# A change to a kernel

A Trainium2 kernel in raw Bass. Each change is traced through the code before it is run; then its result is given, and at the end why.

## The inputs

The reference program's inputs, by name, type and shape:

~~~text
L0_attn_x: float32 [1, 2048, 128]
L0_attn_W_q: float32 [128, 1024]
L0_attn_W_k: float32 [128, 1024]
L0_attn_W_v: float32 [128, 1024]
L0_attn_W_o: float32 [1024, 128]
L0_ffn_router_w: float32 [8, 128]
L0_ffn_expert_bias: float32 [8]
L0_ffn_w1: float32 [8, 256, 128]
L0_ffn_w3: float32 [8, 256, 128]
L0_ffn_w2: float32 [8, 128, 256]
L0_ffn_sw1: float32 [2, 256, 128]
L0_ffn_sw3: float32 [2, 256, 128]
L0_ffn_sw2: float32 [2, 128, 256]
L1_attn_A_log: float32 [128, 16]
L1_attn_W_delta: float32 [128, 128]
L1_attn_W_B: float32 [128, 16]
L1_attn_W_C: float32 [128, 16]
L1_attn_ln_gamma: float32 [128]
L1_attn_ln_beta: float32 [128]
L1_attn_W_ctx: float32 [128, 128]
L1_attn_context_scale: float32 []
L1_attn_W_imp: float32 [128, 128]
L1_ffn_Wr: float32 [128, 8]
L1_ffn_W1: float32 [8, 128, 512]
L1_ffn_b1: float32 [8, 512]
L1_ffn_W2: float32 [8, 512, 128]
L1_ffn_b2: float32 [8, 128]
~~~

## The kernel

This version passes the check below. Parts that the changes do not touch are left out, as marked.

~~~python
from contextlib import ExitStack
import concourse.bass as bass
from concourse import mybir
P = 128
D = 128
T = 2048
NT = T // P
GT = 4
G = GT * P
NG = NT // GT
H, DK = 16, 64
NP = H // 2
E0, NSH, HID = 8, 2, 256
NS = 16
LAG = 3
RS = 4
E1, FF = 8, 512
NF = FF // P
EPS = 1e-5
EULER = 2.718281828459045
ARENA = 20480
F32 = mybir.dt.float32
# ... lines 23 to 25 left out
ALU = mybir.AluOpType
ACT = mybir.ActivationFunctionType
AX = mybir.AxisListType
STAGE1 = ("q0", "q1", "k0", "k1", "v0", "v1", "kt0", "kt1", "a0", "a1", "a2", "a3")
JOBS = ("w0", "w1", "q0", "q1", "b0", "b1", "b2", "b3", "k0", "k1", "wt0", "wt1",
        "v0", "v1", "kt0", "kt1", "o0", "o1", "a0", "a1", "a2", "a3", "y")
RING = 6
def bank_of(job):
    return JOBS.index(job) % RING
def use_of(slot, job, last=NT):
    b = bank_of(job)
    mine = [j for j in JOBS if bank_of(j) == b]
    first = [j for j in mine if j in STAGE1]
    if isinstance(slot, int) and slot == 0:
        return first.index(job) + 1
    if isinstance(slot, int) and slot == last:
        mine_last = [j for j in mine if j not in STAGE1]
        return len(first) + (last - 1) * len(mine) + mine_last.index(job) + 1
    return (slot - 1) * len(mine) + (len(first) + mine.index(job) + 1)
class Steps:
    def __init__(self, eng, sem, base=0):
        self.eng, self.sem, self.base, self.n = eng, sem, base, 0
    def mark(self, ins):
        ins.then_inc(self.sem, 1)
        self.n += 1
    def wait(self):
        self.eng.wait_ge(self.sem, self.base + self.n)
def sandwich(nc, a, out):
    with ExitStack() as ctx:
        def sb(name, shape, dt=F32):
            return ctx.enter_context(nc.sbuf_tensor(name, shape, dt))
        def sem(name):
            return ctx.enter_context(nc.semaphore(name))
        bank = [ctx.enter_context(nc.psum_tensor(f"bank{i}", [P, G], F32)) for i in range(8)]
# ... lines 60 to 63 left out
        neg_half = sb("neg_half", [P, NT])
# ... lines 65 to 68 left out
        xT = sb("xT", [P, T])
# ... lines 70 to 77 left out
        r_val = sb("r_val", [P, GT, D])
# ... lines 79 to 93 left out
        bias = sb("bias", [P, NT, E0])
# ... lines 95 to 101 left out
        W_delta = sb("W_delta", [P, D])
        W_BC3 = sb("W_BC3", [P, 96])
# ... lines 104 to 109 left out
        state = sb("state", [P, NS])
        y_stats = sb("y_stats", [P, GT, 6])
        y_mv = sb("y_mv", [P, GT, 2])
        y_var = sb("y_var", [P, GT])
        y_rstd, y_bias = sb("y_rstd", [P, NG, GT]), sb("y_bias", [P, NG, GT])
        t_rstd, t_bias = sb("t_rstd", [P, NG, GT]), sb("t_bias", [P, NG, GT])
        wait_slot = sb("wait_slot", [P, 1])
        bc = sb("bc", [96, T], BF16)
        bc_mid = sb("bc_mid", [96, G], BF16)
        Wr = sb("Wr", [P, E1])
        b1s = sb("b1s", [P, 2, NF])
        b2s = sb("b2s", [1, 2 * D])
        pooled = sb("pooled", [P, 2])
        pool_part = sb("pool_part", [P, NG])
        lg = sb("lg", [1, 8])
        top8 = sb("top8", [1, 8])
        idx8 = sb("idx8", [1, 8], U32)
        dif = sb("dif", [1, 4])
        wrow = sb("wrow", [1, 2])
        wts = sb("wts", [P, 2])
        attention_only = ExitStack()
        arena = attention_only.enter_context(nc.sbuf_tensor("arena", [P, ARENA], F32))
        at = [0]
        def part(n):
            at[0] += n
            assert at[0] <= ARENA
            return arena[:, at[0] - n:at[0]]
# ... lines 137 to 150 left out
        def mx(name, shape, dt=F32):
            return mixture_only.enter_context(nc.sbuf_tensor(name, shape, dt))
# ... lines 153 to 161 left out
        arena = sb("arena_late", [P, ARENA])
        at[0] = 0
        delta, dx, y_T = [part(T) for _ in range(3)]
        drive = part(RS * G).rearrange("p (b t) -> p b t", b=RS)
        c_sb = part(RS * G).rearrange("p (b t) -> p b t", b=RS)
        hs = part(RS * G).rearrange("p (b t) -> p b t", b=RS)
        hc = part(RS * G).rearrange("p (b t) -> p b t", b=RS)
        at[0] -= RS * G
        soft = part(T)
        bc_rest = hs[0:96, 0, :]
        y_n, z_T, ctx_v = [arena[:, i * 2 * G:(i + 1) * 2 * G].rearrange("p (b t) -> p b t", b=2)
                           for i in range(3)]
        B_bank = (0, 1, 6, 7)
        delta_g = part(G)
        at[0] = 0
        w1s = part(2 * FF).rearrange("p (k f) -> p k f", k=2)
        w2s = part(2 * FF).rearrange("p (k d) -> p k d", k=2)
        w2w = part(2 * FF).rearrange("p (v d) -> p v d", v=2 * NF)
        hg = [part(G) for _ in range(2 * NF)]
# ... lines 181 to 187 left out
        ssm_in = sem("ssm_in")
# ... lines 189 to 193 left out
        xn_ready = sem("xn_ready")
        xT_filled = sem("xT_filled")
        xT_ready = sem("xT_ready")
# ... lines 197 to 216 left out
        ab_filled = sem("ab_filled")
        sil_ready = sem("sil_ready")
        hid_ready = sem("hid_ready")
        ye_filled = sem("ye_filled")
        acc_done = sem("acc_done")
        moe_step = sem("moe_step")
        expA_ready = sem("expA_ready")
        negA_ready = sem("negA_ready")
        zbc_filled = sem("zbc_filled")
        z_step = sem("z_step")
        zlog_ready = sem("zlog_ready")
        delta_ready = sem("delta_ready")
        dx_ready = sem("dx_ready")
        delta_copied = sem("delta_copied")
        head_step = sem("head_step")
        bc_ready = sem("bc_ready")
        B_filled, C_filled = sem("B_filled"), sem("C_filled")
        C_copied_out = sem("C_copied_out")
        decay_ready = sem("decay_ready")
# ... lines 236 to 278 left out
        def _(sp):
            def load_x(g):
                sp.dma_start(x[:, GT * g:GT * g + GT, :], x_dram[:, GT * g:GT * g + GT, :]).then_inc(x_in[g], 16)
# ... lines 282 to 290 left out
            sp.dma_start(routerT[:], a["routerT"]).then_inc(moe_in, 16)
            sp.dma_start(bias[:], a["bias"]).then_inc(moe_in, 16)
            sp.dma_start(rank[:], a["rank"]).then_inc(moe_in, 16)
            sp.dma_start(w1T[:, 0:E0], a["w1T"]).then_inc(moe_in, 16)
# ... lines 295 to 298 left out
            sp.dma_start(w2T[:, E0:], a["sw2T"]).then_inc(moe_in, 16)
            sp.dma_start(select[:], a["select"]).then_inc(ssm_in, 16)
            sp.dma_start(W_delta[:], a["W_delta"]).then_inc(ssm_in, 16)
            for c in range(3):
                sp.dma_start(W_BC3[:, 32 * c:32 * c + NS], a["W_B"]).then_inc(ssm_in, 16)
                sp.dma_start(W_BC3[:, 32 * c + NS:32 * c + 32], a["W_C"]).then_inc(ssm_in, 16)
            sp.dma_start(W_ctx[:], a["W_ctx"]).then_inc(ssm_in, 16)
            sp.dma_start(expA[:], a["A_log"]).then_inc(ssm_in, 16)
            sp.dma_start(gamma[:], a["gamma"]).then_inc(ssm_in, 16)
            sp.dma_start(beta[:], a["beta"]).then_inc(ssm_in, 16)
            sp.dma_start(ctx_scale[:], a["ctx_scale"]).then_inc(ssm_in, 16)
            sp.dma_start(Wr[:], a["Wr"]).then_inc(wr_in, 16)
            sp.wait_ge(idx_ready, 1)
# ... lines 312 to 341 left out
            def result_rstd(n, cols):
                pool.wait_ge(r_var_ready, n + 1)
                pool.tensor_tensor(r_rstd[:, 0:cols], r_var[:, 0:cols], neg_half[:, 0:cols],
                                   ALU.pow).then_inc(r_rstd_ready, 1)
            def next_rstd(n, cols):
                pool.wait_ge(m_var_ready, n + 1)
                pool.tensor_tensor(m_rstd[:, 0:cols], m_var[:, 0:cols], neg_half[:, 0:cols],
                                   ALU.pow).then_inc(m_rstd_ready, 1)
# ... lines 350 to 352 left out
            def lower_part(e):
                pool.wait_ge(w_hi_ready, e + 1)
                for full, hi, lo in ((w1T, w1_hi, w1_lo), (w3T, w3_hi, w3_lo)):
                    ins = pool.tensor_tensor(lo[:, e, :], full[:, e, :], hi[:, e, :].bitcast(F32), ALU.subtract)
                ins.then_inc(w_split_ready, 1)
# ... lines 358 to 369 left out
            def state_group(g):
                for n in range(NS):
                    step = g * NS + n
                    pool.wait_ge(scan_done, step + 1)
                    pool.tensor_tensor(state[:, n:n + 1], hs[:, n % RS, G - 1:G], ones[:, 0:1],
                                       ALU.mult).then_inc(state_saved, 1)
                    pool.wait_ge(C_copied_out, step + 1)
                    if not (isinstance(step, int) and step < RS):
                        pool.wait_ge(yacc_done, step - (RS - 1))
                    pool.tensor_tensor(hc[:, n % RS, :], hs[:, n % RS, :], c_sb[:, n % RS, :],
                                       ALU.mult).then_inc(hc_done, 1)
# ... lines 381 to 398 left out
        def _(pe):
            def input_transposes(layer, groups, after=None):
                for g in groups:
                    n = NG * layer + g
                    if layer == 0:
                        pe.wait_ge(xn_ready, g + 1)
                    else:
                        pe.wait_ge(xn_row_ready, GT * (g + 1))
                    if n >= 2:
                        pe.wait_ge(xT_ready, n - 1)
                    for k in range(GT):
                        last = pe.transpose(bank[6 + g % 2][:, k * P:(k + 1) * P], xn[:, GT * g + k, :], ident[:])
                    last.then_inc(xT_filled, 1)
                    if after and g:
                        after(g - 1)
                if after:
                    after(NG - 1)
# ... lines 416 to 419 left out
                def bank_free(job):
                    n = use_of(s, job)
                    if not (isinstance(n, int) and n == 1):
                        pe.wait_ge(drained[bank_of(job)], n - 1)
                def copied(slot, job):
                    pe.wait_ge(drained[bank_of(job)], use_of(slot, job))
                def done(job, ins):
                    ins.then_inc(filled[bank_of(job)], 1)
# ... lines 428 to 453 left out
                def state_update(target, keys, values, sem_done):
                    for p in range(NP):
                        for r in range(2):
                            h = 2 * p + r
                            ins = pe.matmul(target[DK * r:DK * r + DK, p * DK:(p + 1) * DK],
                                            keys[:, h * DK:(h + 1) * DK], values[:, h * DK:(h + 1) * DK],
                                            start=(not inter and p == 0), stop=True, skip_group_check=True)
                    ins.then_inc(sem_done, 1)
                def projection(job, w_sb):
                    bank_free(job)
                    for i in range(4):
                        p = 4 * int(job[-1]) + i
                        ins = pe.matmul(bank[bank_of(job)][:, i * P:(i + 1) * P], w_sb[:, p * P:(p + 1) * P],
                                        xt[now], start=True, stop=True)
                    done(job, ins)
                def wide_projection(job, w_hi, w_lo):
                    bank_free(job)
                    b = bank[bank_of(job)]
                    cols = slice(G * int(job[-1]), G * int(job[-1]) + G)
                    pe.matmul(b[:], xt_hi[:], w_hi[:, cols], start=True, stop=False)
                    pe.matmul(b[:], xt_hi[:], w_lo[:, cols], start=False, stop=False)
                    done(job, pe.matmul(b[:], xt_lo[:], w_hi[:, cols], start=False, stop=True))
                def scores(job, keys, queries):
                    for i in range(2):
                        p = 2 * int(job[-1]) + i
                        ins = pe.matmul(bank[bank_of(job)][:, i * 2 * P:(i + 1) * 2 * P], keys[:, p * P:(p + 1) * P],
                                        queries[:, p, :, :].rearrange("p r t -> p (r t)"), start=True, stop=True)
                    done(job, ins)
                def turn(job, src):
                    for i in range(4):
                        p = 4 * int(job[-1]) + i
                        ins = pe.transpose(bank[bank_of(job)][:, i * P:(i + 1) * P], src[:, p * P:(p + 1) * P], ident[:])
                    done(job, ins)
# ... lines 487 to 576 left out
                    attention_slot(i * 2 + (2 + u), u)
            attention_slot(NT, 0, last=True)
            def logits(g):
                pe.wait_ge(xT_ready, NG + g + 1)
                for t in range(GT * g, GT * g + GT):
                    ins = pe.matmul(bank[5][:, t * E0:(t + 1) * E0], xT[:, t * P:(t + 1) * P], routerT[:],
                                    start=True, stop=True)
                ins.then_inc(logit_filled, 1)
            pe.wait_ge(moe_in, 16 * 9)
            input_transposes(1, range(NG), logits)
            def expert_out(g, e):
                j = min(e, E0)
                b = bank[4 + j % 2]
                pe.wait_ge(hid_ready, g * 20 + (2 * e + 2))
                if isinstance(g, int) and g == 0 and e == 1:
                    pe.wait_ge(route_step, 1)
                if e <= E0 and not (isinstance(g, int) and g == 0 and j < 2):
                    pe.wait_ge(acc_done, g * (E0 + 1) + (j if j == 0 else j - 1))
                for k in range(GT):
                    for m in range(2):
                        ins = pe.matmul(b[:, k * P:(k + 1) * P], hid[:, e % 2, m, k * P:(k + 1) * P],
                                        w2T[:, e, m, :], start=(k == 0 and m == 0 and e <= E0), stop=(m == 1),
                                        skip_group_check=True)
                ins.then_inc(ye_filled, 1)
            def next_transposes(n):
                pe.wait_ge(xn_ready, n + (1 - NG))
                for k in range(GT):
                    ins = pe.transpose(bank[6][:, k * P:(k + 1) * P], xn[:, k, :], ident[:])
                ins.then_inc(xT_filled, 1)
            def expert_group(g):
                first = isinstance(g, int)
                for e in range(E0 + NSH):
                    for m in range(2):
                        if not (first and e == 0):
                            pe.wait_ge(hid_ready, g * 20 + (2 * e + m - 1))
                        elif m == 0:
                            pe.wait_ge(x_split_ready, 1)
                        if first and m == 0:
                            pe.wait_ge(w_split_ready, e + 1)
                        if m == 0 and not first:
                            pe.wait_ge(x_split_ready, NG)
                        part_m = slice(m * P, (m + 1) * P)
                        x_hi, x_lo = xT_hi[:, bass.ds(g * G, G)], xT_lo[:, bass.ds(g * G, G)]
                        for b, w_hi, w_lo in ((2 * m, w1_hi, w1_lo), (2 * m + 1, w3_hi, w3_lo)):
                            pe.matmul(bank[b][:], w_hi[:, e, part_m], x_hi, start=True, stop=False)
                            pe.matmul(bank[b][:], w_hi[:, e, part_m], x_lo, start=False, stop=False)
                            ins = pe.matmul(bank[b][:], w_lo[:, e, part_m], x_hi, start=False, stop=True)
                        ins.then_inc(ab_filled, 1)
                    if e:
                        expert_out(g, e - 1)
                    elif not first:
                        expert_out(g - 1, E0 + NSH - 1)
                    if e == 7 and not first:
                        next_transposes(g + (2 * NG - 1))
            expert_group(0)
            with pe.Fori(1, NG) as g:
                expert_group(g)
            expert_out(NG - 1, E0 + NSH - 1)
            next_transposes(3 * NG - 1)
            pe.wait_ge(ssm_in, 16 * 13)
            pe.wait_ge(acc_done, NG * (E0 + 1))
            for g in range(NG):
                pe.wait_ge(xT_ready, 2 * NG + g + 1 if g < 2 else 3 * NG)
                pe.matmul(bank[g][0:96, :], W_BC3[:], xT[:, g * G:(g + 1) * G], start=True, stop=True)
                pe.matmul(bank[4 + g][:], W_delta[:], xT[:, g * G:(g + 1) * G], start=True,
                          stop=True).then_inc(zbc_filled, 1)
            def y_sum(g, n):
                pe.wait_ge(hc_done, g * NS + (n + 1))
                if n == 0 and not isinstance(g, int):
                    pe.wait_ge(yT_ready, g)
                pe.matmul(bank[5][:], ident[:], hc[:, n % RS, :], start=(n == 0), stop=(n == NS - 1),
                          skip_group_check=True).then_inc(yacc_done, 1)
            def state_group(g):
                first = isinstance(g, int)
                for n in range(NS):
                    step = g * NS + n
                    if not (first and n < RS):
                        pe.wait_ge(drive_done, step - (RS - 1))
                    elif n == 0:
                        pe.wait_ge(bc_ready, NG)
                        pe.wait_ge(delta_ready, NG)
                    pe.matmul(bank[B_bank[n % RS]][:], select[:, n, :], bc[:, bass.ds(g * G, G)], start=True,
                              stop=True).then_inc(B_filled, 1)
                    if not (first and n == 0):
                        pe.wait_ge(C_copied_out, step)
                    pe.matmul(bank[2][:], select[:, NS + n, :], bc[:, bass.ds(g * G, G)], start=True,
                              stop=True).then_inc(C_filled, 1)
                    if n >= LAG:
                        y_sum(g, n - LAG)
                    elif not first:
                        y_sum(g - 1, NS - LAG + n)
# ... lines 668 to 672 left out
            def tail_in(g):
                pe.wait_ge(yT_ready, g + 1)
                if g >= 2:
                    pe.wait_ge(yn_ready, g - 1)
                for k in range(GT):
                    ins = pe.transpose(bank[g % 2][:, k * P:(k + 1) * P], y_T[:, g * G + k * P:g * G + (k + 1) * P],
                                       ident[:])
                ins.then_inc(ytok_filled, 1)
            tail_in(0)
            tail_in(1)
            for i in range(NG + 2):
# ... lines 684 to 693 left out
                if i >= 2:
                    o = i - 2
                    pe.wait_ge(xn_ready, 2 * NG + o + 1)
                    if o >= 2:
                        pe.wait_ge(xT_ready, 3 * NG + o - 1)
                    for k in range(GT):
                        ins = pe.transpose(bank[4 + o % 2][:, k * P:(k + 1) * P], xn[:, GT * o + k, :], ident[:])
# ... lines 701 to 718 left out
                def out_part(v):
                    pe.wait_ge(w2w_ready, v // NF + 1)
                    pe.wait_ge(gelu_done, g * (2 * NF) + (v + 4) + 1)
                    if v == 0:
                        pe.wait_ge(fv_ready, g + 1)
                    for k in range(GT):
                        ins = pe.matmul(bank[4][:, k * P:(k + 1) * P], hg[v][:, k * P:(k + 1) * P], w2w[:, v, :],
                                        start=(v == 0 and k == 0), stop=(v == 2 * NF - 1), skip_group_check=True)
                    ins.then_inc(yv_done, 1)
# ... lines 728 to 741 left out
        def _(act):
            def input_copies(layer, groups):
                for g in groups:
                    act.wait_ge(xT_filled, NG * layer + g + 1)
                    act.activation(xT[:, g * G:(g + 1) * G], bank[6 + g % 2][:], ACT.Copy).then_inc(xT_ready, 1)
            input_copies(0, [0])
            def tile_input(s, odd):
                act.wait_ge(xT_ready, 1 if isinstance(s, int) and s < GT else NG)
                act.activation(xt[odd], xT[:, s * P:(s + 1) * P] if isinstance(s, int) else xT[:, bass.ds(s * P, P)],
                               ACT.Copy).then_inc(xt_ready, 1)
            def attention_slot(s, odd, first=False, last=False):
                now = odd
                def copy(job, dst):
                    act.wait_ge(filled[bank_of(job)], use_of(s, job))
                    act.activation(dst, bank[bank_of(job)][:], ACT.Copy).then_inc(drained[bank_of(job)], 1)
                def copy_padded(job):
                    act.wait_ge(filled[bank_of(job)], use_of(s, job))
                    p = slice(4 * int(job[-1]), 4 * int(job[-1]) + 4)
                    act.activation(q_T[now][:, p.start * P:p.stop * P], bank[bank_of(job)][:], ACT.Copy)
                    for r in range(2):
                        half = slice(DK * r, DK * r + DK)
                        ins = act.activation(q_pad[now][half, p, r, :],
                                             bank[bank_of(job)][half, :].rearrange("p (n t) -> p n t", n=4), ACT.Copy)
                    ins.then_inc(drained[bank_of(job)], 1)
# ... lines 766 to 797 left out
            input_copies(1, range(NG))
            def next_copy(g):
                act.wait_ge(xT_filled, g + (2 * NG + 1))
                act.activation(wait_slot[:], neg_half[:, 0:1], ACT.Copy)
                dst = xT[:, g * G:(g + 1) * G] if isinstance(g, int) else xT[:, bass.ds(g * G, G)]
                act.activation(dst, bank[6][:], ACT.Copy).then_inc(xT_ready, 1)
            def expert_group(g):
                for e in range(E0 + NSH):
                    for m in range(2):
                        act.wait_ge(ab_filled, g * 20 + (2 * e + m + 1))
                        if not (isinstance(g, int) and e == 0):
                            act.wait_ge(hid_ready, g * 20 + (2 * e + m - 1))
                        act.activation(sil[:, m, :], bank[2 * m][:], ACT.Silu).then_inc(sil_ready, 1)
                    if e == 8 and not isinstance(g, int):
                        next_copy(g - 1)
            expert_group(0)
            with act.Fori(1, NG) as g:
                expert_group(g)
            next_copy(NG - 1)
            act.wait_ge(ssm_in, 16 * 13)
            act.activation(expA[:], expA[:], ACT.Exp).then_inc(expA_ready, 1)
            act.wait_ge(negA_ready, 1)
            for g in range(NG):
                act.wait_ge(zbc_filled, g + 1)
                act.activation(soft[:, g * G:(g + 1) * G], bank[4 + g][:], ACT.Abs).then_inc(z_step, 1)
            for g in range(NG):
                act.wait_ge(z_step, g + 1)
                act.activation(soft[:, g * G:(g + 1) * G], soft[:, g * G:(g + 1) * G], ACT.Exp,
                               scale=-1.0).then_inc(z_step, 1)
            for g in range(NG):
                act.wait_ge(z_step, NG + g + 1)
                act.activation(soft[:, g * G:(g + 1) * G], soft[:, g * G:(g + 1) * G], ACT.Ln,
                               bias=1.0).then_inc(zlog_ready, 1)
            def y_copy(g):
                act.wait_ge(yacc_done, g * NS + NS)
                act.activation(wait_slot[:], neg_half[:, 0:1], ACT.Copy)
                dst = y_T[:, g * G:(g + 1) * G] if isinstance(g, int) else y_T[:, bass.ds(g * G, G)]
                act.activation(dst, bank[5][:], ACT.Copy).then_inc(yT_ready, 1)
            act.wait_ge(delta_ready, NG)
            def state_group(g):
                first = isinstance(g, int)
                for n in range(NS):
                    step = g * NS + n
                    if n == 0:
                        if not first:
                            act.wait_ge(decay_ready, g * NS)
                            act.activation(wait_slot[:], neg_half[:, 0:1], ACT.Copy)
                        act.activation(delta_g, delta[:, bass.ds(g * G, G)], ACT.Copy).then_inc(delta_copied, 1)
                        act.wait_ge(delta_copied, g + 1)
                    act.wait_ge(C_filled, step + 1)
                    if not (first and n < RS):
                        act.wait_ge(hc_done, step - (RS - 1))
                    act.activation(c_sb[:, n % RS, :], bank[2][:], ACT.Copy).then_inc(C_copied_out, 1)
                    if not (first and n < 2):
                        act.wait_ge(scan_done, step - 1)
                    act.activation(bank[3 + n % 2][:], delta_g, ACT.Exp,
                                   scale=negA[:, n:n + 1]).then_inc(decay_ready, 1)
                    if n == LAG and not first:
                        y_copy(g - 1)
# ... lines 857 to 859 left out
            y_copy(NG - 1)
            def normed(dst, src, scale, bias):
                for k in range(GT):
                    ins = act.activation(dst(k), src(k), ACT.Identity, scale=scale[:, k:k + 1], bias=bias[:, k:k + 1])
                return ins
            for i in range(NG + 3):
                if 1 <= i <= NG:
# ... lines 867 to 870 left out
                    act.activation(ctx_v[:, o % 2, :], bank[6 + o % 2][:], ACT.Copy,
                                   scale=ctx_scale[:, 0:1]).then_inc(ctx_drained, 1)
                if i < NG:
                    act.wait_ge(y_bias_ready, i + 1)
# ... lines 875 to 882 left out
                if i < NG:
# ... lines 884 to 886 left out
                    act.activation(z_T[:, i % 2, :], bank[2 + i % 2][:], ACT.Identity, scale=gamma[:, 0:1],
                                   bias=beta[:, 0:1]).then_inc(zT_ready, 1)
                if i >= 3:
                    o = i - 3
                    act.wait_ge(xT_filled, 3 * NG + o + 1)
                    act.activation(xT[:, o * G:(o + 1) * G], bank[4 + o % 2][:], ACT.Copy,
                                   accum_out=pool_part[:, o:o + 1]).then_inc(xT_ready, 1)
            act.wait_ge(b1_in, 32)
            with act.Fori(0, NG) as g:
                for v in range(2 * NF):
                    act.wait_ge(hf_filled, g * (2 * NF) + (v + 1))
                    act.wait_ge(yv_done, g * (2 * NF) + v + 1)
                    act.activation(hg[v], bank[v % 4][:], ACT.Gelu,
                                   bias=b1s[:, v // NF, v % NF:v % NF + 1]).then_inc(gelu_done, 1)
        @block.vector
        def _(dve):
            n_steps = Steps(dve, n_step)
            def normalise(g):
                dve.wait_ge(n_rstd_ready, g + 1)
                for k in range(GT):
                    t = GT * g + k
                    ins = dve.tensor_scalar(xn[:, t, :], x[:, t, :], n_mv[:, t, 0:1], n_rstd[:, t:t + 1],
                                            ALU.subtract, ALU.mult)
                ins.then_inc(xn_ready, 1)
            def weight_split(w, hi, lo, done):
                kv_steps.mark(dve.tensor_copy(hi[:], w[:]))
                kv_steps.wait()
                dve.tensor_tensor(lo[:], w[:], hi[:].bitcast(F32), ALU.subtract).then_inc(done, 1)
            def tile_split(t):
                cols = xT[:, t * P:(t + 1) * P] if isinstance(t, int) else xT[:, bass.ds(t * P, P)]
                dve.tensor_copy(xt_hi[:], cols).then_inc(xt_step, 1)
                dve.wait_ge(xt_step, t + 1)
                dve.tensor_tensor(xt_lo[:], cols, xt_hi[:].bitcast(F32), ALU.subtract).then_inc(xt_split_ready, 1)
# ... lines 920 to 942 left out
            def row_stats(steps, srcs, stats, mv, var, var_ready):
                k_all = len(srcs)
                for k, src in enumerate(srcs):
                    ins = dve.bn_stats(stats[:, k, :], src)
                steps.mark(ins)
                steps.wait()
                dve.memset(var[:, 0:k_all], 0.0)
                for k in range(k_all):
                    ins = dve.bn_aggr(mv[:, k, :], stats[:, k, :])
                steps.mark(ins)
                steps.wait()
                dve.tensor_scalar(var[:, 0:k_all], mv[:, 0:k_all, 1], EPS, None, ALU.add).then_inc(var_ready, 1)
            def scaled(dsts, srcs, mv, rstd):
                for k, (dst, src) in enumerate(zip(dsts, srcs)):
                    ins = dve.tensor_scalar(dst, src, mv[:, k, 0:1], rstd[:, k:k + 1], ALU.subtract, ALU.mult)
                return ins
            def result_stats(steps, srcs):
                row_stats(steps, srcs, r_stats, r_mv, r_var, r_var_ready)
            def next_stats(steps, cols):
                row_stats(steps, [r_new[:, k, :] for k in range(cols)], m_stats, m_mv, m_var, m_var_ready)
# ... lines 963 to 965 left out
                def masked(job, dst):
                    dve.wait_ge(filled[bank_of(job)], use_of(s, job))
                    dve.tensor_tensor(dst, bank[bank_of(job)][:], mask[:], ALU.mult)\
                       .then_inc(drained[bank_of(job)], 1)
                def state_copy(dst, src):
                    for r in range(2):
                        half = slice(DK * r, DK * r + DK)
                        ins = dve.tensor_copy(dst[half, :, half], src[half, :].rearrange("p (n c) -> p n c", n=NP))
                    return ins
# ... lines 975 to 1016 left out
            def upper_parts(e):
                for hi, full in ((w1_hi, w1T), (w3_hi, w3T)):
                    ins = dve.tensor_copy(hi[:, e, :], full[:, e, :])
                ins.then_inc(w_hi_ready, 1)
            def split_x(g):
                cols = slice(g * G, (g + 1) * G)
                x_steps.mark(dve.tensor_copy(xT_hi[:, cols], xT[:, cols]))
                x_steps.wait()
                dve.tensor_tensor(xT_lo[:, cols], xT[:, cols], xT_hi[:, cols].bitcast(F32), ALU.subtract)\
                   .then_inc(x_split_ready, 1)
            x_steps = Steps(dve, x_split_step)
            dve.wait_ge(xT_ready, 2 * NG)
            route = Steps(dve, route_step)
            def step(ins):
                route.mark(ins)
                route.wait()
            def wide(v):
                return v.unsqueeze(2).to_broadcast([P, NT, E0])
            def route_choice(c):
# ... lines 1036 to 1047 left out
                else:
                    dve.tensor_tensor(gate[:, 0, :], top[:, 1, :], top[:, 0, :], ALU.subtract).then_inc(gate_dif, 1)
            def route_weights():
                dve.wait_ge(gate_exp, 1)
                step(dve.tensor_scalar(gate[:, 2, :], gate[:, 1, :], 1.0, None, ALU.add))
                step(dve.reciprocal(gate[:, 2, :], gate[:, 2, :]))
                step(dve.tensor_tensor(gate[:, 3, :], gate[:, 1, :], gate[:, 2, :], ALU.mult))
                step(dve.tensor_tensor(pick[:, 0], pick[:, 0], wide(gate[:, 2, :]), ALU.mult))
                step(dve.tensor_tensor(pick[:, 1], pick[:, 1], wide(gate[:, 3, :]), ALU.mult))
                step(dve.tensor_tensor(combine[:], pick[:, 0], pick[:, 1], ALU.add))
            def new_rows(steps, g, srcs, n_result):
                rows = x[:, g * GT:(g + 1) * GT, :] if isinstance(g, int) else x[:, bass.ds(g * GT, GT), :]
                dve.wait_ge(r_rstd_ready, n_result)
                steps.mark(scaled([r_val[:, k, :] for k in range(GT)], srcs, r_mv, r_rstd))
                steps.wait()
                steps.mark(dve.tensor_tensor(r_new[:], rows, r_val[:], ALU.add))
                steps.wait()
                return dve.tensor_scalar(rows, r_new[:], 1.0, None, ALU.mult)
            moe_rows = [moe_out[:, k, :] for k in range(GT)]
            def add_expert(g, e):
# ... lines 1068 to 1070 left out
                if not (isinstance(g, int) and g == 0 and e == 0):
                    dve.wait_ge(acc_done, g * (E0 + 1) + j)
                if e < E0:
                    for k in range(GT):
# ... lines 1075 to 1080 left out
                else:
                    ins = dve.tensor_tensor(moe_out[:], b[:].rearrange("p (k d) -> p k d", k=GT), acc[:], ALU.add)
                ins.then_inc(acc_done, 1)
            def next_xn(g):
                dve.wait_ge(m_rstd_ready, g + (NT + 1))
                if not isinstance(g, int):
                    dve.wait_ge(xT_filled, g + 2 * NG)
                scaled([xn[:, k, :] for k in range(GT)], [r_new[:, k, :] for k in range(GT)], m_mv, m_rstd)\
                    .then_inc(xn_ready, 1)
            def expert_group(g):
                first = isinstance(g, int)
                steps = None if first else Steps(dve, moe_step, (g - 1) * 6)
                for e in range(E0 + NSH):
                    for m in range(2):
                        dve.wait_ge(sil_ready, g * 20 + (2 * e + m + 1))
                        if not (first and e < 2):
                            dve.wait_ge(ye_filled, g * 10 + e - 1)
                        dve.tensor_tensor(hid[:, e % 2, m, :], bank[2 * m + 1][:], sil[:, m, :], ALU.mult)\
                           .then_inc(hid_ready, 1)
                    if first:
                        if e + 2 < E0 + NSH:
                            upper_parts(e + 2)
                        if e < 2:
                            route_choice(e)
                        elif e == 2:
                            route_weights()
                            add_expert(g, 0)
                        if 4 <= e < 4 + NG - 1:
                            split_x(e - 3)
                    if 1 <= e <= E0 and not (first and e == 1):
                        add_expert(g, e - 1)
                    if not first:
                        if e == 0:
                            add_expert(g - 1, E0 + NSH - 1)
                        elif e == 1:
                            dve.wait_ge(acc_done, g * (E0 + 1))
                            result_stats(steps, moe_rows)
                        elif e == 2:
                            new_rows(steps, g - 1, moe_rows, g + NT)
                        elif e == 4:
                            next_stats(steps, GT)
                        elif e == 5:
                            next_xn(g - 1)
            upper_parts(0)
            upper_parts(1)
            split_x(0)
            expert_group(0)
            with dve.Fori(1, NG) as g:
                expert_group(g)
            last_steps = Steps(dve, moe_step, (NG - 1) * 6)
            add_expert(NG - 1, E0 + NSH - 1)
            dve.wait_ge(acc_done, NG * (E0 + 1))
            result_stats(last_steps, moe_rows)
            new_rows(last_steps, NG - 1, moe_rows, NT + NG)
            next_stats(last_steps, GT)
            dve.wait_ge(xT_filled, 3 * NG - 1)
            next_xn(NG - 1)
            dve.wait_ge(expA_ready, 1)
            dve.tensor_scalar(negA[:], expA[:], -1.0, None, ALU.mult).then_inc(negA_ready, 1)
            head = Steps(dve, head_step)
            for g in range(NG):
                cols = slice(g * G, (g + 1) * G)
                dve.wait_ge(zbc_filled, g + 1)
                head.mark(dve.tensor_copy(bc[:, cols], bank[g][0:96, :]))
                head.wait()
                head.mark(dve.tensor_tensor(bc_rest, bank[g][0:96, :], bc[:, cols], ALU.subtract))
                head.wait()
                head.mark(dve.tensor_copy(bc_mid[:], bc_rest))
                head.wait()
                dve.tensor_copy(bc[32:64, cols], bc_mid[32:64, :])
                dve.tensor_tensor(bc[64:96, cols], bc_rest[64:96, :], bc_mid[64:96, :],
                                  ALU.subtract).then_inc(bc_ready, 1)
            for g in range(NG):
                cols = slice(g * G, (g + 1) * G)
                dve.wait_ge(zlog_ready, g + 1)
                dve.scalar_tensor_tensor(out=delta[:, cols], in0=bank[4 + g][:], scalar=0.0, in1=soft[:, cols],
                                         op0=ALU.max, op1=ALU.add).then_inc(delta_ready, 1)
            dve.wait_ge(state_zeroed, 1)
            def state_group(g):
                first = isinstance(g, int)
                def drive_n(n):
                    if n == 0:
                        dve.wait_ge(dx_ready, g + 1)
                    dve.wait_ge(B_filled, g * NS + (n + 1))
                    if not (first and n < RS):
                        dve.wait_ge(scan_done, g * NS + n - (RS - 1))
                    dve.tensor_tensor(drive[:, n % RS, :], dx[:, bass.ds(g * G, G)], bank[B_bank[n % RS]][:],
                                      ALU.mult).then_inc(drive_done, 1)
                drive_n(0)
                for n in range(NS):
                    step = g * NS + n
                    if n + 1 < NS:
                        drive_n(n + 1)
                    dve.wait_ge(decay_ready, step + 1)
                    dve.wait_ge(drive_done, step + 1)
                    if not (first and n < RS):
                        dve.wait_ge(state_saved, step - (RS - 1))
                        dve.wait_ge(hc_done, step - (RS - 1))
                    dve.tensor_tensor_scan(hs[:, n % RS, :], bank[3 + n % 2][:], drive[:, n % RS, :],
                                           state[:, n:n + 1], ALU.mult, ALU.add).then_inc(scan_done, 1)
            state_group(0)
            with dve.Fori(1, NG) as g:
                state_group(g)
            tail = Steps(dve, tail_step)
            def ctx_rows(g):
                return [ctx_v[:, g % 2, k * P:(k + 1) * P] for k in range(GT)]
            def y_rows(g):
                return [bank[g % 2][:, k * P:(k + 1) * P] for k in range(GT)]
            def bias_of(out, mv, rstd):
                return dve.scalar_tensor_tensor(out=out, in0=mv[:, :, 0], scalar=-1.0, in1=rstd,
                                                op0=ALU.mult, op1=ALU.mult)
            for i in range(NG + 2):
# ... lines 1193 to 1195 left out
                if i >= 2:
# ... lines 1197 to 1202 left out
                    tail.mark(dve.tensor_tensor(rows, rows, r_val[:], ALU.add))
                    tail.wait()
                    row_stats(tail, [rows[:, k, :] for k in range(GT)], m_stats, m_mv, m_var, m_var_ready)
                if i < NG:
# ... lines 1207 to 1211 left out
                if 1 <= i <= NG:
                    dve.wait_ge(ctx_drained, i)
                    result_stats(tail, ctx_rows(i - 1))
            dve.wait_ge(xT_ready, 4 * NG)
            pick_steps = Steps(dve, pick_step)
            def pick_do(ins):
                pick_steps.mark(ins)
                pick_steps.wait()
            pick_do(dve.tensor_reduce(pooled[:, 0:1], pool_part[:], AX.X, ALU.add))
            dve.tensor_scalar(pooled[:, 1:2], pooled[:, 0:1], 1.0 / T, None, ALU.mult).then_inc(pooled_ready, 1)
# ... lines 1222 to 1224 left out
            dve.max_index(idx8[:], top8[:], lg[:]).then_inc(idx_ready, 1)
            dve.tensor_tensor(dif[:, 0:1], top8[:, 1:2], top8[:, 0:1], ALU.subtract).then_inc(dif_ready, 1)
            dve.wait_ge(dexp_ready, 1)
            pick_do(dve.tensor_scalar(dif[:, 2:3], dif[:, 1:2], 1.0, None, ALU.add))
# ... lines 1229 to 1231 left out
            for g in range(NG):
                cols = slice(g * G, (g + 1) * G)
                xf_steps.mark(dve.tensor_copy(xT_hi[:, cols], xT[:, cols]))
                xf_steps.wait()
                dve.tensor_tensor(xT_lo[:, cols], xT[:, cols], xT_hi[:, cols].bitcast(F32), ALU.subtract)\
                   .then_inc(xf_split_ready, 1)
            w1s_steps = Steps(dve, w1s_step)
            for k in range(2):
                dve.wait_ge(w1_in[k], 16)
                w1s_steps.mark(dve.tensor_copy(w1s_hi[:, k, :], w1s[:, k, :]))
                w1s_steps.wait()
                dve.tensor_tensor(w1s_lo[:, k, :], w1s[:, k, :], w1s_hi[:, k, :].bitcast(F32), ALU.subtract)\
                   .then_inc(w1s_split_ready, 1)
# ... lines 1245 to 1271 left out
def kernel(**inputs):
# ... lines 1273 to 1282 left out
    arrays = {
        "x": i["L0_attn_x"].reshape(T, D),
        "ident": np.eye(P, dtype=np.float32),
        "mask": np.tile(later, (1, GT)),
# ... lines 1287 to 1306 left out
    aps = {k[:-5]: nc.dram_tensor(k, v.shape, mybir.dt.from_np(v.dtype), kind="ExternalInput").ap()
           for k, v in arrays.items()}
    out = nc.dram_tensor("out_dram", (1, T, D), F32, kind="ExternalOutput").ap()
# ... lines 1310 to 1313 left out
~~~

## The check

Each version is built for the chip and then run in the instruction-level simulator with its race detector on. The run must end, and the outputs must be finite and agree with the reference within bounds. A version can fail by a data race, a semaphore race, a deadlock, NaN or inf, wrong values, a read of memory that it has not written, or a refusal by the build. The simulator fills memory that was never written with NaN and refuses most reads of bytes that still belong to an earlier tile.

## Change 1, to the kernel above

~~~diff
--- before.py
+++ after.py
@@ -116,6 +116,9 @@
         wait_slot = sb("wait_slot", [P, 1])
         bc = sb("bc", [96, T], BF16)
         bc_mid = sb("bc_mid", [96, G], BF16)
+        bc_rest = r_val[0:96].rearrange("p k d -> p (k d)")
+        z_all = sb("z_all", [P, (NG - 1) * G])
+        wait_slot_v = sb("wait_slot_v", [P, 2])
         Wr = sb("Wr", [P, E1])
         b1s = sb("b1s", [P, 2, NF])
         b2s = sb("b2s", [1, 2 * D])
@@ -168,7 +171,6 @@
         hc = part(RS * G).rearrange("p (b t) -> p b t", b=RS)
         at[0] -= RS * G
         soft = part(T)
-        bc_rest = hs[0:96, 0, :]
         y_n, z_T, ctx_v = [arena[:, i * 2 * G:(i + 1) * 2 * G].rearrange("p (b t) -> p b t", b=2)
                            for i in range(3)]
         B_bank = (0, 1, 6, 7)
@@ -223,6 +225,7 @@
         expA_ready = sem("expA_ready")
         negA_ready = sem("negA_ready")
         zbc_filled = sem("zbc_filled")
+        z_copied = sem("z_copied")
         z_step = sem("z_step")
         zlog_ready = sem("zlog_ready")
         delta_ready = sem("delta_ready")
@@ -583,6 +586,7 @@
                                     start=True, stop=True)
                 ins.then_inc(logit_filled, 1)
             pe.wait_ge(moe_in, 16 * 9)
+            pe.wait_ge(ssm_in, 16 * 13)
             input_transposes(1, range(NG), logits)
             def expert_out(g, e):
                 j = min(e, E0)
@@ -603,6 +607,11 @@
                 for k in range(GT):
                     ins = pe.transpose(bank[6][:, k * P:(k + 1) * P], xn[:, k, :], ident[:])
                 ins.then_inc(xT_filled, 1)
+            def state_projections(g):
+                pe.wait_ge(xT_ready, g + (2 * NG + 1))
+                cols = xT[:, g * G:(g + 1) * G] if isinstance(g, int) else xT[:, bass.ds(g * G, G)]
+                pe.matmul(bank[7][0:96, :], W_BC3[:], cols, start=True, stop=True)
+                pe.matmul(bank[6][:], W_delta[:], cols, start=True, stop=True).then_inc(zbc_filled, 1)
             def expert_group(g):
                 first = isinstance(g, int)
                 for e in range(E0 + NSH):
@@ -626,20 +635,16 @@
                         expert_out(g, e - 1)
                     elif not first:
                         expert_out(g - 1, E0 + NSH - 1)
-                    if e == 7 and not first:
+                    if e == 6 and not first:
                         next_transposes(g + (2 * NG - 1))
+                    if e == 8 and not first:
+                        state_projections(g - 1)
             expert_group(0)
             with pe.Fori(1, NG) as g:
                 expert_group(g)
             expert_out(NG - 1, E0 + NSH - 1)
             next_transposes(3 * NG - 1)
-            pe.wait_ge(ssm_in, 16 * 13)
-            pe.wait_ge(acc_done, NG * (E0 + 1))
-            for g in range(NG):
-                pe.wait_ge(xT_ready, 2 * NG + g + 1 if g < 2 else 3 * NG)
-                pe.matmul(bank[g][0:96, :], W_BC3[:], xT[:, g * G:(g + 1) * G], start=True, stop=True)
-                pe.matmul(bank[4 + g][:], W_delta[:], xT[:, g * G:(g + 1) * G], start=True,
-                          stop=True).then_inc(zbc_filled, 1)
+            state_projections(NG - 1)
             def y_sum(g, n):
                 pe.wait_ge(hc_done, g * NS + (n + 1))
                 if n == 0 and not isinstance(g, int):
@@ -808,26 +813,35 @@
                         if not (isinstance(g, int) and e == 0):
                             act.wait_ge(hid_ready, g * 20 + (2 * e + m - 1))
                         act.activation(sil[:, m, :], bank[2 * m][:], ACT.Silu).then_inc(sil_ready, 1)
-                    if e == 8 and not isinstance(g, int):
+                    if e == 7 and not isinstance(g, int):
                         next_copy(g - 1)
+                    if e == 9 and not isinstance(g, int):
+                        act.wait_ge(zbc_filled, g)
+                        act.activation(wait_slot[:], neg_half[:, 0:1], ACT.Copy)
+                        act.activation(z_all[:, bass.ds((g - 1) * G, G)], bank[6][:], ACT.Copy).then_inc(z_copied, 1)
             expert_group(0)
             with act.Fori(1, NG) as g:
                 expert_group(g)
-            next_copy(NG - 1)
+            def softplus_terms(groups, source):
+                for g in groups:
+                    act.activation(soft[:, g * G:(g + 1) * G], source(g), ACT.Abs).then_inc(z_step, 1)
+                base = 2 * groups[0]
+                for n, g in enumerate(groups):
+                    act.wait_ge(z_step, base + n + 1)
+                    act.activation(soft[:, g * G:(g + 1) * G], soft[:, g * G:(g + 1) * G], ACT.Exp,
+                                   scale=-1.0).then_inc(z_step, 1)
+                for n, g in enumerate(groups):
+                    act.wait_ge(z_step, base + len(groups) + n + 1)
+                    act.activation(soft[:, g * G:(g + 1) * G], soft[:, g * G:(g + 1) * G], ACT.Ln,
+                                   bias=1.0).then_inc(zlog_ready, 1)
             act.wait_ge(ssm_in, 16 * 13)
             act.activation(expA[:], expA[:], ACT.Exp).then_inc(expA_ready, 1)
+            act.wait_ge(z_copied, NG - 1)
+            softplus_terms(range(NG - 1), lambda g: z_all[:, g * G:(g + 1) * G])
+            next_copy(NG - 1)
+            act.wait_ge(zbc_filled, NG)
+            softplus_terms([NG - 1], lambda g: bank[6][:])
             act.wait_ge(negA_ready, 1)
-            for g in range(NG):
-                act.wait_ge(zbc_filled, g + 1)
-                act.activation(soft[:, g * G:(g + 1) * G], bank[4 + g][:], ACT.Abs).then_inc(z_step, 1)
-            for g in range(NG):
-                act.wait_ge(z_step, g + 1)
-                act.activation(soft[:, g * G:(g + 1) * G], soft[:, g * G:(g + 1) * G], ACT.Exp,
-                               scale=-1.0).then_inc(z_step, 1)
-            for g in range(NG):
-                act.wait_ge(z_step, NG + g + 1)
-                act.activation(soft[:, g * G:(g + 1) * G], soft[:, g * G:(g + 1) * G], ACT.Ln,
-                               bias=1.0).then_inc(zlog_ready, 1)
             def y_copy(g):
                 act.wait_ge(yacc_done, g * NS + NS)
                 act.activation(wait_slot[:], neg_half[:, 0:1], ACT.Copy)
@@ -1087,6 +1101,26 @@
                     dve.wait_ge(xT_filled, g + 2 * NG)
                 scaled([xn[:, k, :] for k in range(GT)], [r_new[:, k, :] for k in range(GT)], m_mv, m_rstd)\
                     .then_inc(xn_ready, 1)
+            def split_bc(g):
+                cols = slice(g * G, (g + 1) * G) if isinstance(g, int) else bass.ds(g * G, G)
+                head = Steps(dve, head_step, g * 3)
+                dve.wait_ge(zbc_filled, g + 1)
+                dve.memset(wait_slot_v[:, 0:1], 0.0)
+                head.mark(dve.tensor_copy(bc[:, cols], bank[7][0:96, :]))
+                head.wait()
+                head.mark(dve.tensor_tensor(bc_rest, bank[7][0:96, :], bc[:, cols], ALU.subtract))
+                head.wait()
+                head.mark(dve.tensor_copy(bc_mid[:], bc_rest))
+                head.wait()
+                dve.memset(wait_slot_v[:, 1:2], 0.0)
+                dve.tensor_copy(bc[32:64, cols], bc_mid[32:64, :])
+                dve.tensor_tensor(bc[64:96, cols], bc_rest[64:96, :], bc_mid[64:96, :],
+                                  ALU.subtract).then_inc(bc_ready, 1)
+            def delta_of(g, z):
+                cols = slice(g * G, (g + 1) * G)
+                dve.wait_ge(zlog_ready, g + 1)
+                dve.scalar_tensor_tensor(out=delta[:, cols], in0=z, scalar=0.0, in1=soft[:, cols],
+                                         op0=ALU.max, op1=ALU.add).then_inc(delta_ready, 1)
             def expert_group(g):
                 first = isinstance(g, int)
                 steps = None if first else Steps(dve, moe_step, (g - 1) * 6)
@@ -1121,6 +1155,8 @@
                             next_stats(steps, GT)
                         elif e == 5:
                             next_xn(g - 1)
+                        elif e == 9:
+                            split_bc(g - 1)
             upper_parts(0)
             upper_parts(1)
             split_x(0)
@@ -1137,24 +1173,10 @@
             next_xn(NG - 1)
             dve.wait_ge(expA_ready, 1)
             dve.tensor_scalar(negA[:], expA[:], -1.0, None, ALU.mult).then_inc(negA_ready, 1)
-            head = Steps(dve, head_step)
-            for g in range(NG):
-                cols = slice(g * G, (g + 1) * G)
-                dve.wait_ge(zbc_filled, g + 1)
-                head.mark(dve.tensor_copy(bc[:, cols], bank[g][0:96, :]))
-                head.wait()
-                head.mark(dve.tensor_tensor(bc_rest, bank[g][0:96, :], bc[:, cols], ALU.subtract))
-                head.wait()
-                head.mark(dve.tensor_copy(bc_mid[:], bc_rest))
-                head.wait()
-                dve.tensor_copy(bc[32:64, cols], bc_mid[32:64, :])
-                dve.tensor_tensor(bc[64:96, cols], bc_rest[64:96, :], bc_mid[64:96, :],
-                                  ALU.subtract).then_inc(bc_ready, 1)
-            for g in range(NG):
-                cols = slice(g * G, (g + 1) * G)
-                dve.wait_ge(zlog_ready, g + 1)
-                dve.scalar_tensor_tensor(out=delta[:, cols], in0=bank[4 + g][:], scalar=0.0, in1=soft[:, cols],
-                                         op0=ALU.max, op1=ALU.add).then_inc(delta_ready, 1)
+            for g in range(NG - 1):
+                delta_of(g, z_all[:, g * G:(g + 1) * G])
+            split_bc(NG - 1)
+            delta_of(NG - 1, bank[6][:])
             dve.wait_ge(state_zeroed, 1)
             def state_group(g):
                 first = isinstance(g, int)
~~~

### Trace

**Step 1. The diff, hunk by hunk.**
- Buffers: `bc_rest` becomes a [96, 512] view of `r_val`. `z_all` [128, 1536] F32 (6 KiB per partition) and `wait_slot_v` (8 bytes) are new, and the `hs` alias is removed.
- Semaphore `z_copied` is new.
- PE: `ssm_in` is awaited before the layer-1 transposes. `next_transposes` moves from e=7 to e=6. `state_projections` (bank 7 for B and C, bank 6 for delta) is new at e=8 and once after the loop. The head block over banks 0 to 7 goes, with its waits on `acc_done` and `xT_ready`.
- ACT: `next_copy` moves from e=8 to e=7. At e=9 bank 6 is copied to `z_all`. The softplus block is split into groups 0 to 2 and group 3.
- DVE: `split_bc` runs at e=9 and once after the loop, and `delta_of` replaces the second head loop.

**Step 2. `bc_rest` in `r_val`.** [96, 4, 128] merges to [96, 512] F32 and matches `bank[7][0:96, :]`. The printed users of `r_val` are all on DVE. `new_rows` at e=2 writes it and then does `steps.wait()` before and after reading it, and `split_bc` follows at e=9. Each of `split_bc`'s dependent steps has `head.wait()`. The next write to `r_val` is a whole group later on the same queue, behind DVE's own waits on its later increments (`acc_done` and `moe_step`). This closes.

**Step 3. Head counts.** `Steps(dve, head_step, g * 3)` marks three times per group: groups 0, 1, 2 and 3 wait for 1–3, 4–6, 7–9 and 10–12. In the loop the argument is g−1, so `zbc_filled` is awaited at 1, 2, 3, and at 4 after it. The counts agree.

**Step 4. Can the moved loop work deadlock?** Trip g=1:
- DVE at e=5 does `next_xn(0)`, which waits `xT_filled` 8 (4+4 from the two input layers) and raises `xn_ready` to 5.
- PE at e=6 calls `next_transposes(8)`, which waits `xn_ready` 5 and raises `xT_filled` to 9.
- ACT at e=7 waits for 9 and raises `xT_ready` to 9.
- PE at e=8 waits `xT_ready` 0+9 and raises `zbc_filled` to 1.
- ACT and DVE wait for that 1 only at e=9, after the e=9 products.

PE at e=8 needs `hid_ready` up to e=7 only, so nothing circles back. Trips 2 and 3 shift every count by one. The counts close.

**Step 5. `ssm_in`.** The increments number select 1, W_delta 1, the three-copy loop 6, and W_ctx, A_log, gamma, beta and ctx_scale 5, which gives 13. The printed loads from `sw2T` to `ctx_scale` have no wait between them, so the early PE wait can be met.

**Step 6. Bank 7.** In trip 1, `xT_ready` 9 covers the input copies that read bank 7. In trip 2, PE at e=8 waits for `hid_ready` values that DVE issues after the earlier `split_bc`, whose bank reads were finished by `head.wait()`. For the last group, `next_xn(3)` follows `split_bc(2)` on DVE, and PE takes `xn_ready` 8 from it. Bank 7 closes.

**Step 7. Bank 6 inside the loop.** The order per trip is transpose (e=6), ACT copy to `xT` (e=7), delta matmul (e=8), ACT copy to `z_all` (e=9). The matmul waits for the `next_copy` through `xT_ready`. Is the next trip's transpose ordered after the `z_all` copy? After trip 1's copy, ACT issues trip 2's Silu. Its `sil_ready` feeds `hid_ready`, and PE waits on that before e=6. ACT is FIFO, so trips 1 to 2 and 2 to 3 close.

**Step 8. Bank 6 when the loop ends.** Trip 3, ACT at e=9 issues, in order:
- Silu m=0 and Silu m=1, the latter raising `sil_ready` to 80.
- `act.wait_ge(zbc_filled, g)` with g=3, a dummy, then `act.activation(z_all..., bank[6][:], ACT.Copy).then_inc(z_copied, 1)`.

No Silu follows. On PE, after the loop, `expert_out(NG - 1, 9)` waits `hid_ready` 80. DVE raises that after `sil_ready` 80, which comes before the bank 6 copy. Then `next_transposes(3 * NG - 1)` waits `xn_ready` 11−3 = 8 and writes bank 6.

Does `xn_ready` 8 carry anything later from ACT? It comes from `next_xn(NG - 1)`. Besides DVE's waits on its own `head_step` and `moe_step`, the printed waits before that are `split_bc(2)` on `zbc_filled` 3 (PE), `acc_done` 36 (DVE), `r_rstd_ready` and `m_rstd_ready` (Pool, fed by DVE's `r_var_ready` and `m_var_ready`), and `xT_filled` 11 (PE). None is raised by ACT after its copy. `add_expert` is partly left out, but its visible waits and purpose concern `acc_done`, and nothing printed there waits on ACT.

**Step 9. Does another semaphore close it?** `z_copied` is awaited in one printed place, `act.wait_ge(z_copied, NG - 1)`, on ACT itself. PE's next wait on ACT is `xT_ready` 12 in `state_projections(NG - 1)`, after the transposes. In the old code the last in-loop bank 6 read was `next_copy(2)` at e=8. The e=9 Silu, and so `hid_ready` 80, came after it, and that carried the order. The new read stands behind the last Silu and has lost that chain. ACT's read of bank 6 and PE's transposes into bank 6 are therefore unordered, over the same bytes. The Trainium skill states that a TensorE write and a ScalarE read on one bank and quadrant collide, with no arbitration.

**Step 10. The `soft` overlay.** `arena_late` is allocated after tensors entered on `mixture_only`, and the closing lines are left out. If it reuses their bytes, ACT's Abs into `soft` (elements 12288 to 14335) now runs before `acc_done` 36, because for groups 0 to 2 it stands ahead of `next_copy(NG - 1)` and needs only `ssm_in` and counts raised inside the loop. The layout is not printed, so this stays a second possible race.

**Step 11. The tail.** Bank 6's last delta has readers Abs and `delta_of(3)`. PE's state loop waits `bc_ready` 4 and `delta_ready` 4 before it writes B into banks 0, 1, 6 and 7. The `z_all` groups are read by DVE after `zlog_ready`, which ACT raises after its `z_copied` wait. Both close.

**Step 12. Forecast.** Shapes, counts and in-loop order hold up. The fault met first is ACT's last `z_all` copy from bank 6 against PE's post-loop transposes into that bank, unordered by any printed wait. In practice DVE's long chain of statistics probably delays the transposes past the copy, so values may well come out right, but a race detector should report it. The `soft` overlay may be a second report.

Verdict before the run: it fails with a data race (chance of passing: 13 in 100).

### Result

The version failed with a data race.

~~~text
PsumBankConflict: PSUM bank conflict (core 0): PE WRITE(bank6) and the earlier Activation READ(bank6) both use PSUM bank 6, partitions 0-31, and nothing orders them: the earlier instruction is Activation instruction #404 and engine PE is only synchronized with Activation instructions through #402.
Prior Instruction I-2871 : ACT Activation out=[dt.float32@z_all_set:R[Activation_tmp_2869][[1536, 128], [1, 512]]] in=[dt.float32@bank6_set:[[512, 128], [1, 512]], 0, 1, 0] func=ActivationFunctionType.Copy  update:S[z_copied]++1
Current Instruction I-1913 :  PE Matmult wait:S[xn_ready]>=8 out=[dt.float32@bank6_set:[[512, 128], [1, 128]]] in=[dt.float32@ident_set:[[128, 128], [1, 128]], dt.float32@xn_set:[[2048, 128], [1, 128]]] start_tensor_calc=True stop_tensor_calc=True is_transpose=True tile_size=(128, 128) tile_position=(0, 0) 
~~~

## Trying a fix

Steps 7 to 9 found this. The prior read is ACT's last copy into `z_all` (Activation #404); the current write is PE's post-loop transpose after `xn_ready` 8, with PE synchronized only through #402. The repair here carries `z_copied` 3 to PE before that transpose; in-loop copies already have their chain.

~~~diff
--- before.py
+++ after.py
@@ -644,4 +644,5 @@
                 expert_group(g)
             expert_out(NG - 1, E0 + NSH - 1)
+            pe.wait_ge(z_copied, NG - 1)
             next_transposes(3 * NG - 1)
             state_projections(NG - 1)
~~~

Three loop trips raise `z_copied` to 3, so the new wait covers the last bank 6 read. ACT reaches that copy using only `zbc_filled` 3 and `ab_filled` 80, both raised before PE waits, so no cycle arises. The count never passes 3. The remaining risk is step 12's second report: the earlier Abs into `soft` may overlie mixture tensors still in use, though much of that work probably ran before this report. Chance of passing: 82 in 100.

The patched version passed the check.

The run confirms that the wait orders the last bank 6 copy before PE's transposes, and the `soft` overlay drew no report; the patched version was not run on a chip. The patch cures the fault, gives up only the unsafe overlap, and no other printed place needs the mend. The forecast's "using only" is false: on its last trip ACT also waits for `hid_ready` 78 and `xT_filled` 11, neither needing the blocked transposes.

## Why change 1 failed

The PSUM page of the Trainium skill gives the rule: accesses by two engines to one PSUM bank and quadrant must be ordered. Before the change the last bank 6 read inside the loop, `next_copy(2)` at e=8, stood before the e=9 Silus, which carried the order to PE.

On a chip an overlap would raise `PSUM_COLLISION` and corrupt the read, by the same page, and a late copy would read transposed data. Whether the two meet in time is not run.

The trace in hindsight. The forecast was right. Steps 8 and 9 decided it and hold. One remark in step 2 is false: after `split_bc` at e=9 the next write to `r_val` is not a whole group later but in `new_rows` at e=2 of the next trip, and after trip 3 in the `new_rows` that follows the loop. Its conclusion stands, because between the two DVE waits on its own later increments (`acc_done` and `moe_step`).

Step 8 left `add_expert` open in part; the message shows that nothing there supplied the order. Step 10 rested on the unprinted arena layout. The patched version keeps the same early Abs into `soft` and adds no wait for it, and the detector reported nothing, so that doubt is closed for the checker; the chip is not settled by it. Step 12's guess that DVE's statistics delay the transposes is not run.

To carry over. When a read of a buffer that another engine rewrites, in PSUM or SBUF, is added at the end of a loop body, behind the last instruction whose semaphore feeds the writer, check the last trip separately: the next trip's chain that ordered it is missing before the code after the loop.
